# A change to a kernel

A Trainium2 kernel in raw Bass. Each change is traced through the code before it is run; then its result is given, and at the end why.

## The inputs

From the reference program:

~~~python
kernel_name = 'mk_flamingo_gated_d2_seqx_r4_71dd19'
~~~

The reference program's inputs, by name, type and shape:

~~~text
x: float32 [32, 256, 256]
ctx_1024: float32 [32, 256, 256]
g_xattn: float32 [2]
g_ffn: float32 [2]
L0_xattn_wq: float32 [256, 256]
L0_xattn_wk: float32 [256, 256]
L0_xattn_wv: float32 [256, 256]
L0_xattn_wo: float32 [256, 256]
L0_ffn_fast_b: float32 [16, 16]
L0_ffn_w_fc: float32 [1024, 256]
L0_ffn_w_proj: float32 [256, 1024]
L0_ffn_u: float32 [1024, 16]
L0_ffn_v: float32 [16, 256]
L0_ffn_gate: float32 []
L1_ffn_w1: float32 [1024, 256]
L1_ffn_b1: float32 [1024]
L1_ffn_w2: float32 [256, 1024]
L1_ffn_b2: float32 [256]
~~~

## The kernel

This version passes the check below. Parts that the changes do not touch are left out, as marked.

~~~python
from contextlib import ExitStack
import numpy as np
import concourse.bass as bass
from concourse import mybir
F32 = mybir.dt.float32
BF16 = mybir.dt.bfloat16
F16 = mybir.dt.float16
F32R = mybir.dt.float32r
I32 = mybir.dt.int32
ALU = mybir.AluOpType
ACT = mybir.ActivationFunctionType
AX = mybir.AxisListType
P = 128
NB, S, D = 32, 256, 256
NH, DH = 16, 16
F = 1024
RANK = 16
T = S // P
C = D // P
FT = F // P
EPS = 1e-5
BIG = 3.0e38
MAGIC = 12582912.0
RSQRT_SEED = float(0x5F3759DF)
HPG = 4
NG = NH // HPG
HW = P // HPG
NPAIR = 8
Q_PARTS = [0, 1, 0, 1, 2, 0]
K_PARTS = [0, 0, 1, 1, 0, 2]
MAXROW = DH * len(Q_PARTS)
ROWS = 8
NCH = S // ROWS
NBLK = 4
BW = S // NBLK
NSTEP = NCH + NBLK - 1
ND = 4
LEFT = 1024.0
class Batch:
    def __init__(self, half, p):
        self.half, self.p = half, p
        self.n = 2 * half + p
    def off(self, k):
        k += self.p
        return Batch(self.half + k // 2, k % 2)
def done(eng, sem, count, most, tick=None):
    if isinstance(count, int):
        if count <= 0:
            return
        count = min(count, most)
        eng.wait_ge(sem, count)
        return
    eng.wait_ge(sem, count)
    if tick is not None:
        eng.sem_inc(tick, 1)
class Chain:
    def __init__(self, eng, sem):
        self.eng, self.sem, self.base, self.n = eng, sem, 0, 0
    def tick(self, ins):
        self.n += 1
        ins.then_inc(self.sem, 1)
    def link(self, ins):
        self.tick(ins)
        self.hold()
    def hold(self):
        self.eng.wait_ge(self.sem, self.base + self.n)
    def tick_event(self):
        self.n += 1
        self.eng.sem_inc(self.sem, 1)
def newton_rsqrt(v, ch, x, y, a):
    ch.link(v.tensor_scalar(y.bitcast(I32), x.bitcast(I32), -0.5, RSQRT_SEED, ALU.mult, ALU.add))
    for _ in range(3):
        ch.link(v.scalar_tensor_tensor(a, y, -0.5, y, ALU.mult, ALU.mult))
        ch.link(v.tensor_tensor(a, a, x, ALU.mult))
        ch.link(v.scalar_tensor_tensor(y, a, 1.5, y, ALU.add, ALU.mult))
def attention_phase(nc, io, scr):
    with ExitStack() as ctx:
        def sb(name, shape, dt=F32):
            return ctx.enter_context(nc.sbuf_tensor(name, shape, dt))
        def sem(name):
            return ctx.enter_context(nc.semaphore(name))
# ... lines 82 to 121 left out
        s1 = [ctx.enter_context(nc.psum_tensor(f"s1_{r}", [P, T, S], F32)) for r in range(2)]
        s2 = [ctx.enter_context(nc.psum_tensor(f"s2_{r}", [P, T, S], F32)) for r in range(2)]
        oacc = ctx.enter_context(nc.psum_tensor("oacc", [P, 2, S], F32))
        wb = [ctx.enter_context(nc.psum_tensor(f"wb{r}", [P, 2, S], F32)) for r in range(3)]
        (B_TURN_X, B_KEYS, B_TURN_ON, B_PROJ, B_OUT, B_QUERIES, B_VALUES, B_TURN_Y, B_XH2, B_PRODUCTS, B_NORMS,
         B_TURN_O0, B_FC0, B_FC1, B_FC2, B_MAX, B_FC3, B_TURN_O1) = (wb[u % 3] for u in range(18))
        B_FC, B_TURN_O = (B_FC0, B_FC1, B_FC2, B_FC3), (B_TURN_O0, B_TURN_O1)
        names = ["xhat_t", "q_mm", "k_mm", "v_mm", "max_t", "o_t", "on_t", "wo_mm", "xh2_t",
                 "fc_mm", "pr_mm", "y_t", "bb_mm", "ab_mm", "s1_mm", "s2_mm", "av_mm",
                 "xT_cp", "qh_cp", "kh_cp", "vw_cp", "onT_cp", "x2T_cp", "x2_low", "low_mm", "low_cp", "low_low", "relu", "expd", "o_cp", "yT_cp", "bb_cp",
                 "dist", "aa_sum",
                 "ln1", "q_rem", "k_rem", "maxed", "max_split", "normed", "x1_res", "ln2", "x2_res", "ln3",
# ... lines 134 to 140 left out
        NQ = len(K_PARTS) + len(Q_PARTS)
# ... lines 142 to 162 left out
        def there(b):
            return not isinstance(b.n, int) or 0 <= b.n < NB
        @block.sync
        def _(sp):
            def w(s, count, most=NB):
                done(sp, e[s] if isinstance(s, str) else s, count, most, e["sp_tick"])
            def load_x(b):
                w("ln1", b.n - 1)
                sp.dma_start(xin[b.p][:], x_d[b.n].rearrange(tok, p=P)).then_inc(x_in[b.p], 16)
            def load_res(b):
                w("x1_res", b.n - 1)
                sp.dma_start(xres[b.p][:], x_d[b.n].rearrange(tok, p=P)).then_inc(xr_in[b.p], 16)
            def load_ctx(b):
                w("aa_sum", T * (b.n - 1), T * NB)
                sp.dma_start(cin[b.p][:], c_d[b.n].rearrange(tok, p=P)).then_inc(c_in[b.p], 16)
            def load_ctx_turned(b):
                w("v_mm", b.n - 1)
                sp.dma_start(cT[b.p][:], ct_d[b.n].rearrange(feat, p=P)).then_inc(cT_in[b.p], 16)
            def load_ctx_products(b):
                w("ab_mm", b.n - 1)
                sp.dma_start(cD[b.p][:], ct_d[b.n].rearrange(feat, p=P)).then_inc(cD_in[b.p], 16)
            def parts_out(b, parts, made, out, dram):
                w(made, b.n + 1)
                for half in range(2):
                    w(kq_in[1 - b.p][half], 16 * NQ * (b.off(-1).half + 1), 16 * NQ * NB)
                sp.dma_start(dram.rearrange("a (m p) t -> p (a m) t", p=P),
                             parts[:].rearrange("p a m t -> p (a m) t")).then_inc(e[out], 16)
            def stack_in(b, half, out, dram, st, order):
                w("s2_mm", NH * (b.n - 2) + NH // 2 * (half + 1), NH * NB)
                w(out, 16 * (b.n + 1), 16 * NB)
                heads = slice(NH // 2 * half, NH // 2 * (half + 1))
                for blk, part in enumerate(order):
                    sp.dma_start(st[b.p][DH * blk:DH * blk + DH, heads, :],
                                 dram[part].rearrange("(h r) t -> r h t", r=DH)[:, heads, :])\
                        .then_inc(kq_in[b.p][half], 16)
            def max_rows(b):
                w("max_split", b.n + 1)
                w("s2_mm", NH * (b.n - 1), NH * NB)
                for part in range(2):
                    sp.dma_start(qst[b.p][MAXROW + part:MAXROW + part + 1, :, :].rearrange("o h (a t) -> o (h a) t", t=P),
                                 nsp[:, part:part + 1, :].rearrange("m o t -> m o t")).then_inc(e["max_in"], 16)
            def store_x2(b):
                w("x2_res", b.n + 1)
                sp.dma_start(scr["x2"][b.n].rearrange(tok, p=P), x2[:]).then_inc(e["x2_out"], 16)
            def store_d(b):
                w("dist", b.n + 1)
                for t in range(T):
                    sp.dma_start(scr["d"].rearrange("k b (t p) c -> p t b k c", p=P)[:, t, b.n, :, :],
                                 dd[:, t, :].rearrange("p (k c) -> p k c", c=BW)).then_inc(e["d_out"], 16)
            def iteration(i):
                s, a, ct, x, z, y = i.off(1), i.off(2), i.off(3), i.off(4), i.off(-1), i.off(-2)
                if there(s):
                    stack_in(s, 1, "k_out", scr["k"], kst, K_PARTS)
                    stack_in(s, 1, "q_out", scr["q"], qst, Q_PARTS)
                if there(x):
                    load_x(x)
                if there(i):
                    load_res(i)
                    load_ctx(i)
                if there(z):
                    load_ctx_products(z)
                if there(a):
                    parts_out(a, kp, "k_parts", "k_out", scr["k"])
                if there(y):
                    store_x2(y)
                if there(ct):
                    load_ctx_turned(ct)
                if there(a):
                    parts_out(a, qp, "q_parts", "q_out", scr["q"])
                    stack_in(a, 0, "k_out", scr["k"], kst, K_PARTS)
                if there(y):
                    store_d(y)
                if there(a):
                    stack_in(a, 0, "q_out", scr["q"], qst, Q_PARTS)
                if there(s):
                    max_rows(s)
# ... lines 239 to 242 left out
        def _(pe):
            def w(s, count, most=NB):
                done(pe, e[s] if isinstance(s, str) else s, count, most)
            def transposes(dst, src):
                for c in range(C):
                    for t in range(T):
                        last = pe.transpose(dst[:, c, t * P:t * P + P], src[:, t, c * P:c * P + P], ident[:])
                return last
            def project(bank, wt, src, s):
                for m in range(C):
                    for c in range(C):
                        last = pe.matmul(bank[:, m, :], wt[:, c, m * P:m * P + P], src[:, c, :],
                                         start=(c == 0), stop=(c == C - 1))
                last.then_inc(e[s], 1)
            def turn_x(b):
                w("ln1", b.n + 1)
                w("max_split", b.n - 1), w("xT_cp", b.n)
                transposes(B_TURN_X, xhat).then_inc(e["xhat_t"], 1)
            def keys(b):
                w(cT_in[b.p], 16 * (b.half + 1), 16 * NB)
                w("relu", 4 * (b.n - 3), 4 * NB), w("kh_cp", b.n), w("k_rem", b.n)
                project(B_KEYS, wkT, cT[b.p], "k_mm")
            def turn_on(b):
                w("normed", 2 * (b.n + 1), 2 * NB)
                transposes(B_TURN_ON, on).then_inc(e["on_t"], 1)
            def proj(b, t):
                if t == 0:
                    w("sq_low", 4 * (b.n + 1), 4 * NB)
                    w("xT_cp", b.n + 5), w("max_split", b.n + 3)
                for f in range(FT):
                    pe.matmul(B_PROJ[:, t, :], r2l[:, f, t * P:t * P + P], wprT[:, f, :], start=(f == 0), stop=False)
                    last = pe.matmul(B_PROJ[:, t, :], r2h[:, f, t * P:t * P + P], wprT[:, f, :],
                                     start=False, stop=(f == FT - 1))
                if t == T - 1:
                    last.then_inc(e["pr_mm"], 1)
            def out_proj(b):
                w("onT_cp", b.n + 1)
                w("kh_cp", b.n + 4), w("k_rem", b.n + 4), w("relu", 4 * b.n, 4 * NB)
                for t in range(T):
                    for c in range(C):
                        last = pe.matmul(B_OUT[:, t, :], onT[:, c, t * P:t * P + P], woT[:, c, :],
                                         start=(c == 0), stop=(c == C - 1))
                last.then_inc(e["wo_mm"], 1)
            def queries(b):
                w("xT_cp", b.n + 1)
                w("onT_cp", b.n - 2), w("qh_cp", b.n), w("q_rem", b.n)
                project(B_QUERIES, wqT, xT, "q_mm")
            def values_proj(b):
                w("x2_res", b.n - 2)
                w(cT_in[b.p], 16 * (b.half + 1), 16 * NB)
                for t in range(T):
                    for c in range(C):
                        last = pe.matmul(B_VALUES[:, t, :], cT[b.p][:, c, t * P:t * P + P], wvT[:, c, :],
                                         start=(c == 0), stop=(c == C - 1))
                last.then_inc(e["v_mm"], 1)
            def scores1(b, lo, hi):
                for h in range(lo, hi):
                    w("maxed", NH * b.n + h - 1, NH * NB)
                    if h % (NH // 2) == 0:
                        half = h // (NH // 2)
                        w(kq_in[b.p][half], 16 * NQ * (b.half + 1), 16 * NQ * NB)
                    for t in range(T):
                        last = pe.matmul(s1[h % 2][:, t, :], qst[b.p][0:MAXROW, h, t * P:t * P + P],
                                         kst[b.p][0:MAXROW, h, :], start=True, stop=True)
                    last.then_inc(e["s1_mm"], 1)
            def max_transpose(b):
                w("maxed", NH * (b.n + 1), NH * NB)
                w("relu", 4 * (b.n - 2) + 1, 4 * NB), w("vw_cp", b.n + 1)
                pe.transpose(B_MAX[0:2 * NH, 0, 0:P], nmax[:], ident[:]).then_inc(e["max_t"], 1)
            def scores2(b, lo, hi):
                for h in range(lo, hi):
                    w("expd", NH * b.n + h - 1, NH * NB)
                    if h == 0:
                        w("max_in", 32 * (b.n + 1), 32 * NB)
                    for t in range(T):
                        last = pe.matmul(s2[h % 2][:, t, :], kst[b.p][:, h, t * P:t * P + P], qst[b.p][:, h, :],
                                         start=True, stop=True)
                    last.then_inc(e["s2_mm"], 1)
            def values(b, g):
                w("expd", NH * b.n + HPG * (g + 1), NH * NB)
                if g == 0:
                    w("vw_cp", b.n + 1)
                w("o_cp", NG * b.n + g, NG * NB)
                for t in range(T):
                    for j in range(HPG):
                        last = pe.matmul(oacc[HW * j:HW * j + HW, g % 2, :], vw[b.p][:, t, HPG * g + j, :],
                                         pt[(HPG * g + j) % (2 * HPG)][:, t, :],
                                         start=(t == 0), stop=(t == T - 1))
                last.then_inc(e["av_mm"], 1)
            def turn_o(b, half):
                w("o_cp", NG * b.n + 2 * half + 2, NG * NB)
                if half == 0:
                    w("x2T_cp", b.n), w("x2_low", b.n), w("qh_cp", b.n + 3), w("q_rem", b.n + 3)
                else:
                    w("relu", 4 * (b.n - 1) + 3, 4 * NB), w("normed", 2 * b.n + 1, 2 * NB)
                for g in range(2):
                    for t in range(T):
                        last = pe.transpose(B_TURN_O[half][:, t, g * P:g * P + P],
                                            osb[:, 2 * half + g, t * P:t * P + P], ident[:])
                last.then_inc(e["o_t"], 1)
            def turn_y(b):
                w("ln3", b.n + 1)
                w("x1_res", b.n + 2)
                transposes(B_TURN_Y, yn).then_inc(e["y_t"], 1)
            def turn_xh2(b):
                w("ln2", b.n + 1)
                w("qh_cp", b.n + 4), w("q_rem", b.n + 4)
                transposes(B_XH2, xh2).then_inc(e["xh2_t"], 1)
            def products(b):
                w("yT_cp", b.n + 1), w(cD_in[b.p], 16 * (b.half + 1), 16 * NB)
                w("vw_cp", b.n + 4)
                for t in range(T):
                    for c in range(C):
                        last = pe.matmul(B_PRODUCTS[:, t, :], cD[b.p][:, c, t * P:t * P + P], yT[:, c, :],
                                         start=(c == 0), stop=(c == C - 1))
                last.then_inc(e["ab_mm"], 1)
            def row_norms(b):
                w("y_sq", b.n + 1)
                for c in range(C):
                    last = pe.matmul(B_NORMS[:, 0, :], ones[:], ysq[:, c, :], start=(c == 0), stop=(c == C - 1))
                last.then_inc(e["bb_mm"], 1)
            def low_rank(b):
                w("x2T_cp", b.n + 1), w("x2_low", b.n + 1)
                w("x1_res", b.n + 1), w("low_low", b.n)
                for c in range(C):
                    pe.matmul(B_NORMS[:, 1, :], low1[:, c, :], x2h[:, c, :], start=(c == 0), stop=False)
                    last = pe.matmul(B_NORMS[:, 1, :], low1[:, c, :], x2l[:, c, :], start=False, stop=(c == C - 1))
                last.then_inc(e["low_mm"], 1)
            def fc(b, k):
                if k == 0:
                    w("x2T_cp", b.n + 1), w("x2_low", b.n + 1), w("low_low", b.n + 1), w("low_cp", b.n + 1)
                    w("d_part", b.n), w("vw_cp", b.n + 3)
                elif k == 1:
                    w("bb_cp", b.n)
                elif k == 2:
                    w("normed", 2 * (b.n + 1) + 1, 2 * NB)
                else:
                    w("relu", 4 * b.n + 2, 4 * NB)
                for j in range(2):
                    f = 2 * k + j
                    for c in range(C):
                        pe.matmul(B_FC[k][:, j, :], wfcT[:, c, f * P:f * P + P], x2l[:, c, :], start=(c == 0), stop=False)
                        pe.matmul(B_FC[k][:, j, :], wfcT[:, c, f * P:f * P + P], x2h[:, c, :], start=False, stop=False)
                    last = pe.matmul(B_FC[k][:, j, :], low2[:, f * P:f * P + P], lowt[:], start=False, stop=True)
                last.then_inc(e["fc_mm"], 1)
            def iteration(i):
                s, a, z, y = i.off(1), i.off(2), i.off(-1), i.off(-2)
                if there(a):
                    turn_x(a)
                    keys(a)
                if there(z):
                    turn_on(z)
                if there(s):
                    scores1(s, 0, 2)
                if there(y):
                    proj(y, 0)
                if there(s):
                    scores1(s, 2, 4)
                if there(i):
                    scores2(i, 0, 2)
                if there(y):
                    proj(y, 1)
                if there(s):
                    scores1(s, 4, 6)
                if there(i):
                    scores2(i, 2, 4)
                if there(z):
                    out_proj(z)
                if there(a):
                    queries(a)
                if there(i):
                    values(i, 0)
                    scores2(i, 4, 6)
                if there(s):
                    values_proj(s)
                    scores1(s, 6, 8)
                if there(i):
                    scores2(i, 6, 8)
                    values(i, 1)
                if there(y):
                    turn_y(y)
                if there(z):
                    turn_xh2(z)
                if there(y):
                    products(y)
                    row_norms(y)
                if there(z):
                    low_rank(z)
                if there(i):
                    scores2(i, 8, 10)
                if there(s):
                    scores1(s, 8, 10)
                if there(i):
                    turn_o(i, 0)
                if there(z):
                    fc(z, 0)
                if there(i):
                    scores2(i, 10, 12)
                if there(s):
                    scores1(s, 10, 12)
                if there(z):
                    fc(z, 1)
                if there(i):
                    scores2(i, 12, 14)
                if there(s):
                    scores1(s, 12, 14)
                if there(i):
                    values(i, 2)
                    scores2(i, 14, 16)
                if there(s):
                    scores1(s, 14, 16)
                if there(z):
                    fc(z, 2)
                if there(i):
                    values(i, 3)
                if there(s):
                    max_transpose(s)
                if there(z):
                    fc(z, 3)
                if there(i):
                    turn_o(i, 1)
            run(iteration, pe)
        @block.scalar
        def _(act):
            def w(s, count, most=NB):
                done(act, e[s] if isinstance(s, str) else s, count, most)
            def xT_copy(b):
                w("xhat_t", b.n + 1), w("q_mm", b.n)
                act.activation(xT[:], B_TURN_X[:], ACT.Copy).then_inc(e["xT_cp"], 1)
            def kh_copy(b):
                w("k_mm", b.n + 1), w("k_out", 16 * b.n, 16 * NB)
                act.activation(kp[:, 0, :, :], B_KEYS[:], ACT.Copy).then_inc(e["kh_cp"], 1)
            def qh_copy(b):
                w("q_mm", b.n + 1), w("q_out", 16 * b.n, 16 * NB)
                act.activation(qp[:, 0, :, :], B_QUERIES[:], ACT.Copy, scale=1.0 / 16).then_inc(e["qh_cp"], 1)
            def middle_part(b, rem, r, parts, s):
                w(rem, b.n + 1)
                act.activation(parts[:, 1, :, :], r[:], ACT.Copy).then_inc(e[s], 1)
            def onT_copy(b):
                w("on_t", b.n + 1), w("wo_mm", b.n)
                act.activation(onT[:], B_TURN_ON[:], ACT.Copy).then_inc(e["onT_cp"], 1)
            def values_copy(b):
                w("v_mm", b.n + 1), w("av_mm", NG * (b.n - 1), NG * NB)
                for t in range(T):
                    last = act.activation(vw[b.p][:, t, :, 0:DH], B_VALUES[:, t, :].rearrange("p (h m) -> p h m", m=DH),
                                          ACT.Copy)
                last.then_inc(e["vw_cp"], 1)
            def exps(b, lo, hi):
                for h in range(lo, hi):
                    w("s2_mm", NH * b.n + h + 1, NH * NB)
                    w("av_mm", NG * b.n + h // HPG - 1, NG * NB)
                    act.activation(pt[h % (2 * HPG)][:], s2[h % 2][:], ACT.Exp).then_inc(e["expd"], 1)
            def copy_group(b, g):
                w("av_mm", NG * b.n + g + 1, NG * NB)
                w("o_t", 2 * (b.n - 1) + g // 2 + 1, 2 * NB)
                act.activation(osb[:, g, :], oacc[:, g % 2, :], ACT.Copy).then_inc(e["o_cp"], 1)
            def yT_copy(b):
                w("y_t", b.n + 1), w("ab_mm", b.n), w("y_sq", b.n)
                act.activation(yT[:], B_TURN_Y[:], ACT.Copy).then_inc(e["yT_cp"], 1)
            def xh2_copy(b):
                w("xh2_t", b.n + 1), w("fc_mm", 4 * b.n, 4 * NB)
                act.activation(x2h[:], B_XH2[:], ACT.Copy).then_inc(e["x2T_cp"], 1)
            def low_copy(b):
                w("low_mm", b.n + 1), w("fc_mm", 4 * b.n, 4 * NB)
                act.activation(lowt[:], B_NORMS[:, 1, :], ACT.Copy).then_inc(e["low_cp"], 1)
            def bb_copy(b):
                w("bb_mm", b.n + 1), w("low_mm", b.n + 2), w("d_part", b.n)
                act.activation(bbs[:], B_NORMS[:, 0, :], ACT.Copy).then_inc(e["bb_cp"], 1)
            def relu(b, k):
                w("fc_mm", 4 * b.n + k + 1, 4 * NB)
                w("squared", 4 * b.n + k - 1, 4 * NB)
                for j in range(2):
                    last = act.activation(rl[:, k % 2, j, :], B_FC[k][:, j, :], ACT.Relu,
                                          scale=fscl[:, 2 * k + j:2 * k + j + 1])
                last.then_inc(e["relu"], 1)
                w("relu", 4 * b.n + k + 1, 4 * NB)
                if k == 0:
                    w("pr_mm", b.n)
                act.activation(r2h[:, 2 * k:2 * k + 2, :], rl[:, k % 2], ACT.Square).then_inc(e["sq_high"], 1)
            def ctx_squares(b):
                w(c_in[b.p], 16 * (b.half + 1), 16 * NB)
                w("dist", b.n - 1)
                for t in range(T):
                    w("aa_sum", T * b.n + t, T * NB)
                    act.activation(junk[:], cin[b.p][:, t, :], ACT.Square, accum_out=aa[b.p][:, t:t + 1])\
                        .then_inc(e["aa_sum"], 1)
            def distance(b):
                w("d_part", b.n + 1), w("d_out", 16 * T * b.n, 16 * T * NB)
                w("aa_sum", T * (b.n + 1), T * NB)
                for t in range(T):
                    last = act.activation(dd[:, t, :], dt_[:, t, :], ACT.Relu, bias=aa[b.p][:, t:t + 1])
                last.then_inc(e["dist"], 1)
            def iteration(i):
                s, a, z, y = i.off(1), i.off(2), i.off(-1), i.off(-2)
                if there(a):
                    xT_copy(a)
                    kh_copy(a)
                if there(z):
                    onT_copy(z)
                if there(a):
                    middle_part(a, "k_rem", kr, kp, "k_parts_mid")
                if there(z):
                    ctx_squares(z)
                if there(i):
                    exps(i, 0, 4)
                if there(a):
                    qh_copy(a)
                if there(i):
                    copy_group(i, 0)
                    exps(i, 4, 6)
                if there(a):
                    middle_part(a, "q_rem", qr, qp, "q_parts_mid")
                if there(s):
                    values_copy(s)
                if there(i):
                    exps(i, 6, 8)
                    copy_group(i, 1)
                if there(y):
                    yT_copy(y)
                if there(z):
                    xh2_copy(z)
                if there(y):
                    bb_copy(y)
                if there(z):
                    low_copy(z)
                if there(i):
                    exps(i, 8, 10)
                if there(z):
                    relu(z, 0)
                if there(y):
                    distance(y)
                if there(i):
                    exps(i, 10, 12)
                if there(z):
                    relu(z, 1)
                if there(i):
                    exps(i, 12, 14)
                    copy_group(i, 2)
                    exps(i, 14, 16)
                if there(z):
                    relu(z, 2)
                if there(i):
                    copy_group(i, 3)
                if there(z):
                    relu(z, 3)
            run(iteration, act)
        @block.vector
        def _(v):
            sc, nc_ = Chain(v, e["stats_chain"]), Chain(v, e["norm_chain"])
            def w(s, count, most=NB):
                done(v, e[s] if isinstance(s, str) else s, count, most)
            def stats(src, slot):
                for t in range(T):
                    sc.tick(v.bn_stats(ln_st[:, T * slot + t, :], src[:, t, :]))
            def aggregate(lo, hi):
                sc.hold()
                sc.tick_event()
                for col in range(T * lo, T * hi):
                    sc.tick(v.bn_aggr(ln_mv[:, col, :], ln_st[:, col, :]))
                sc.hold()
            def apply_norm(dst, src, s, slot):
                for t in range(T):
                    col = T * slot + t
                    last = v.tensor_scalar(dst[:, t, :], src[:, t, :], ln_mv[:, col, 0:1],
                                           ln_y[:, col:col + 1], ALU.subtract, ALU.mult)
                last.then_inc(e[s], 1)
            def x_stats(b):
                w(x_in[b.p], 16 * (b.half + 1), 16 * NB)
                stats(xin[b.p], 0)
            def ln1(b):
                w("xhat_t", b.n)
                apply_norm(xhat, xin[b.p], "ln1", 0)
            def split_max(b):
                w("max_t", b.n + 1), w("max_in", 32 * b.n, 32 * NB)
                sc.link(v.tensor_copy(nsp[:, 0, :], B_MAX[0:2 * NH, 0, 0:P]))
                v.tensor_tensor(nsp[:, 1, :], B_MAX[0:2 * NH, 0, 0:P], nsp[:, 0, :], ALU.subtract)\
                    .then_inc(e["max_split"], 1)
            def k_remainder(b):
                w("k_mm", b.n + 1), w("kh_cp", b.n + 1), w("k_parts", b.n)
                v.tensor_tensor(kr[:], B_KEYS[:], kp[:, 0, :, :], ALU.subtract).then_inc(e["k_rem"], 1)
            def q_remainder(b):
                w("q_mm", b.n + 1), w("qh_cp", b.n + 1), w("q_parts", b.n)
                v.scalar_tensor_tensor(qr[:], B_QUERIES[:], 1.0 / 16, qp[:, 0, :, :], ALU.mult, ALU.subtract)\
                    .then_inc(e["q_rem"], 1)
            def residual1(b):
                w("wo_mm", b.n + 1), w(xr_in[b.p], 16 * (b.half + 1), 16 * NB)
                w("x2_res", b.n - 1)
                v.scalar_tensor_tensor(x1[b.p][:], B_OUT[:], gates[:, 0:1], xres[b.p][:], ALU.mult, ALU.add)\
                    .then_inc(e["x1_res"], 1)
                w("x1_res", b.n + 1)
                stats(x1[b.p], 1)
            def ln2(b):
                w("xh2_t", b.n)
                apply_norm(xh2, x1[b.p], "ln2", 1)
            def low_squares(b, k):
                w("squared", 4 * b.n + k + 1, 4 * NB), w("sq_high", 4 * b.n + k + 1, 4 * NB)
                if k == 0:
                    w("pr_mm", b.n)
                v.tensor_tensor(r2l[:, 2 * k:2 * k + 2, :], r2[:], r2h[:, 2 * k:2 * k + 2, :], ALU.subtract)\
                    .then_inc(e["sq_low"], 1)
            def low_half(b):
                w("xh2_t", b.n + 1), w("x2T_cp", b.n + 1), w("fc_mm", 4 * b.n, 4 * NB)
                v.tensor_tensor(x2l[:], B_XH2[:], x2h[:], ALU.subtract).then_inc(e["x2_low"], 1)
            def low_rank_half(b):
                w("low_mm", b.n + 1), w("low_cp", b.n + 1)
                for q in (1, 3):
                    rows = slice(32 * q, 32 * q + 32)
                    last = v.tensor_tensor(lowt[rows, :], B_NORMS[rows, 1, :], lowt[rows, :], ALU.subtract)
                last.then_inc(e["low_low"], 1)
            def residual2(b):
                w("pr_mm", b.n + 1), w("x2_out", 16 * b.n, 16 * NB)
                nc_.link(v.tensor_tensor(x2[:], B_PROJ[:], gpr[:], ALU.mult))
                v.tensor_tensor(x2[:], x2[:], x1[b.p][:], ALU.add)\
                    .then_inc(e["x2_res"], 1)
                w("x2_res", b.n + 1)
                stats(x2, 2)
            def ln3(b):
                w("y_t", b.n)
                apply_norm(yn, x2, "ln3", 2)
            def maxima(b, lo, hi):
                for h in range(lo, hi):
                    w("s1_mm", NH * b.n + h + 1, NH * NB)
                    if h == 0:
                        w("max_t", b.n)
                    v.tensor_reduce(nmax[:, T * h:T * h + T], s1[h % 2][:], AX.X, ALU.max, negate=True)\
                        .then_inc(e["maxed"], 1)
            def distance_part(b):
                w("ab_mm", b.n + 1), w("bb_cp", b.n + 1), w("dist", b.n)
                for t in range(T):
                    last = v.scalar_tensor_tensor(dt_[:, t, :], B_PRODUCTS[:, t, :], -2.0, bbs[:], ALU.mult, ALU.add)
                last.then_inc(e["d_part"], 1)
            def normalise(b, half):
                w("o_t", 2 * b.n + half + 1, 2 * NB), w("normed", 2 * b.n + half, 2 * NB)
                o = B_TURN_O[half][:].rearrange("p t (h m) -> p t h m", m=HW)
                nc_.link(v.reciprocal(rs[:], o[:, :, :, DH]))
                w("on_t", b.n)
                v.tensor_tensor(on[:, :, half * P:half * P + P].rearrange("p t (h m) -> p t h m", m=DH),
                                o[:, :, :, 0:DH], rs[:].unsqueeze(3).broadcast_to((P, T, NH // 2, DH)), ALU.mult)\
                    .then_inc(e["normed"], 1)
            def iteration(i):
                s, a, nx, z, y = i.off(1), i.off(2), i.off(3), i.off(-1), i.off(-2)
                if there(a):
                    k_remainder(a)
                if there(nx):
                    x_stats(nx)
                if there(s):
                    maxima(s, 0, 4)
                if there(y):
                    residual2(y)
                if there(s):
                    maxima(s, 4, 6)
                if there(z):
                    residual1(z)
                slots = [k for k, b in enumerate((nx, z, y)) if there(b)]
                if slots:
                    aggregate(slots[0], slots[-1] + 1)
                    c = slice(T * slots[0], T * (slots[-1] + 1))
                    vv, yy, aa_ = ln_v[:, c], ln_y[:, c], ln_a[:, c]
                    nc_.link(v.tensor_scalar(vv, ln_mv[:, c, 1], EPS, None, ALU.add))
                    newton_rsqrt(v, nc_, vv, yy, aa_)
                if there(y):
                    ln3(y)
                if there(z):
                    ln2(z)
                if there(a):
                    q_remainder(a)
                if there(nx):
                    ln1(nx)
                if there(s):
                    maxima(s, 6, 8)
                if there(z):
                    low_half(z)
                    low_rank_half(z)
                if there(y):
                    distance_part(y)
                if there(s):
                    maxima(s, 8, 10)
                if there(i):
                    normalise(i, 0)
                if there(s):
                    maxima(s, 10, 12)
                if there(z):
                    low_squares(z, 0)
                if there(s):
                    maxima(s, 12, 14)
                if there(z):
                    low_squares(z, 1)
                if there(s):
                    maxima(s, 14, 16)
                    split_max(s)
                if there(z):
                    low_squares(z, 2)
                if there(i):
                    normalise(i, 1)
                if there(z):
                    low_squares(z, 3)
            run(iteration, v, (sc, nc_))
        @block.gpsimd
        def _(pool):
            def w(s, count, most=NB):
                done(pool, e[s], count, most, e["pool_tick"])
            def parts(b, made, r, pt_):
                w(made + "_mid", b.n + 1)
                pool.tensor_tensor(pt_[:, 2, :, :], r[:], pt_[:, 1, :, :], ALU.subtract).then_inc(e[made], 1)
            def squares(b):
                for k in range(4):
                    w("relu", 4 * b.n + k + 1, 4 * NB)
                    w("sq_low", 4 * b.n + k, 4 * NB)
                    pool.tensor_tensor(r2[:], rl[:, k % 2], rl[:, k % 2], ALU.mult)\
                        .then_inc(e["squared"], 1)
            def y_squares(b):
                w("yT_cp", b.n + 1), w("bb_mm", b.n)
                pool.tensor_tensor(ysq[:], yT[:], yT[:], ALU.mult).then_inc(e["y_sq"], 1)
            def iteration(i):
                a, z, y = i.off(2), i.off(-1), i.off(-2)
                if there(a):
                    parts(a, "k_parts", kr, kp)
                    parts(a, "q_parts", qr, qp)
                if there(y):
                    y_squares(y)
                if there(z):
                    squares(z)
            run(iteration, pool)
def setup_weights(nc, io, o):
    with ExitStack() as ctx:
        def sb(name, shape, dt=F32):
            return ctx.enter_context(nc.sbuf_tensor(name, shape, dt))
        def sem(name):
            return ctx.enter_context(nc.semaphore(name))
# ... lines 772 to 779 left out
        ps = [ctx.enter_context(nc.psum_tensor(f"su{r}", [P, 4 * P], F32)) for r in range(6)]
# ... lines 781 to 814 left out
        def _(act):
            act.wait_ge(small, 96)
            act.activation(o["gates"][:], gin[:, 0:4], ACT.Tanh).then_inc(tanhd, 1)
            act.wait_ge(tanhd, 1)
# ... lines 819 to 910 left out
def alignment_phase(nc, io, scr, vin, vout):
    with ExitStack() as ctx:
        def sb(name, shape, dt=F32):
            return ctx.enter_context(nc.sbuf_tensor(name, shape, dt))
        def sem(name):
            return ctx.enter_context(nc.semaphore(name))
# ... lines 917 to 929 left out
        gate = [ctx.enter_context(nc.psum_tensor(f"gate{p}", [P, ROWS, BW], F32)) for p in range(2)]
        diff = [ctx.enter_context(nc.psum_tensor(f"diff{p}", [P, ROWS, BW], F32)) for p in range(2)]
        ps = [ctx.enter_context(nc.psum_tensor(f"pp{r}", [P, 512], F32)) for r in range(4)]
# ... lines 933 to 939 left out
        def live(s):
            return [k for k in range(NBLK) if 0 <= s - k < NCH]
        def quad(k):
            return slice(NB * k, NB * k + NB)
        def loaded(s):
            return 16 * sum(len(live(x)) for x in range(s % ND, s + 1, ND))
        def stored(s):
            return 16 * sum(len(live(x)) for x in range(s % 2, s + 1, 2))
        @block.sync
        def _(sp):
            def load(s):
                if s >= ND:
                    sp.wait_ge(chained, s - ND + 1)
                for k in live(s):
                    lo = (s - k) * ROWS
                    sp.dma_start(dist[s % ND][quad(k), :, :], scr["d"][k, :, lo:lo + ROWS, :]).then_inc(d_in[s % ND], 16)
            def store(s):
                sp.wait_ge(stepped, s + 1)
                for k in live(s):
                    lo = (s - k) * ROWS
                    sp.dma_start(steps[:, lo:lo + ROWS, k * BW:k * BW + BW], step[s % 2][quad(k), :, :])\
                        .then_inc(g_in[s % 2], 16)
# ... lines 962 to 993 left out
            def root(s):
                act.wait_ge(d_in[s % ND], loaded(s))
                act.activation(dist[s % ND][:], dist[s % ND][:], ACT.Sqrt).then_inc(rooted, 1)
            def exchange(s):
                act.wait_ge(chained, s + 1)
                for k in range(NBLK - 1):
                    last = act.activation(cost[1 - s % 2][quad(k + 1), :, 0:1], cost[s % 2][quad(k), :, BW:BW + 1], ACT.Copy)
                last.then_inc(exchanged, 1)
            def carry_on(s):
                act.wait_ge(lasted, s + 1)
                for k in range(NBLK - 1):
                    last = act.activation(carry[1 - s % 2][quad(k + 1), :], far[s % 2][quad(k), :, BW - 1], ACT.Copy)
                last.then_inc(carried, 1)
            def evacuate(s):
                act.wait_ge(diffed, s + 1)
                if s >= 2:
                    act.wait_ge(g_in[s % 2], stored(s - 2))
                act.activation(step[s % 2][:], diff[s % 2][:], ACT.Copy, bias=1.0, scale=0.5).then_inc(stepped, 1)
# ... lines 1012 to 1025 left out
            def gates_of(s):
                q = s % 2
                pe.wait_ge(flags, s + 1)
                if s >= 2:
                    pe.wait_ge(lasted, s - 1)
                pe.matmul(gate[q][:], one16[:], diag[q][:], start=True, stop=False)
                pe.matmul(gate[q][:], left16[:], left[q][:], start=False, stop=True).then_inc(gated, 1)
            def differences(s):
                q = s % 2
                pe.wait_ge(lasted, s + 1)
                if s >= 1:
                    pe.wait_ge(carried, s)
                if s >= 2:
                    pe.wait_ge(stepped, s - 1)
                pe.matmul(diff[q][:], neg16[:], far[q][:], start=True, stop=False)
                pe.matmul(diff[q][:, :, 1:BW], one16[:], far[q][:, :, 0:BW - 1], start=False, stop=False)
                pe.matmul(diff[q][:, :, 0], one16[:], carry[q][:], start=False, stop=True).then_inc(diffed, 1)
# ... lines 1043 to 1060 left out
            def top(s):
                q = s % 2
                v.wait_ge(gated, s + 1)
                if s >= 1:
                    v.wait_ge(carried, s)
                v.scalar_tensor_tensor(gate[q][:, :, 0], carry[q][:], 2.0, gate[q][:, :, 0], ALU.add, ALU.min)\
                    .then_inc(topped, 1)
            def last_up(s):
                q = s % 2
                v.wait_ge(topped, s + 1)
                if s >= 2:
                    v.wait_ge(diffed, s - 1)
                v.tensor_tensor_scan(far[q][:].rearrange("p r c -> p (r c)"), adds[:].rearrange("p r c -> p (r c)"),
                                     gate[q][:].rearrange("p r c -> p (r c)"), 0.0, ALU.add, ALU.min).then_inc(lasted, 1)
# ... lines 1075 to 1121 left out
def last_layer_phase(nc, io, scr, vin, vout, out):
    with ExitStack() as ctx:
        def sb(name, shape, dt=F32):
            return ctx.enter_context(nc.sbuf_tensor(name, shape, dt))
        def sem(name):
            return ctx.enter_context(nc.semaphore(name))
# ... lines 1128 to 1155 left out
        pe_x = ctx.enter_context(nc.psum_tensor("pe_x", [P, T, D], F32))
        pt_x = ctx.enter_context(nc.psum_tensor("pt_x", [P, C + 1, S], BF16))
        ph = [ctx.enter_context(nc.psum_tensor(f"ph{t}", [P, F], F32)) for t in range(T)]
        pt_h = ctx.enter_context(nc.psum_tensor("pt_h", [P, FT, P], BF16))
        po = ctx.enter_context(nc.psum_tensor("po", [P, T, D], F32))
# ... lines 1161 to 1170 left out
        FIRST, LAST = -6, NB + 2
        def there(n):
            return 0 <= n < NB
        @block.sync
        def _(sp):
            def w(s, count):
                if count > 0:
                    sp.wait_ge(e[s], count)
            def load(n):
                w("expand", n - 2)
                sp.dma_start(cx[n % 3][:], io["ctx_1024"][n].rearrange(tok, p=P)).then_inc(cx_in[n % 3], 16)
                w("x3_res", n - 2)
                sp.dma_start(x2[n % 3][:], scr["x2"][n].rearrange(tok, p=P)).then_inc(x2_in[n % 3], 16)
            def store(n):
                w("x4_res", n + 1)
                sp.dma_start(out[n].rearrange(tok, p=P), xo[n % 2][:]).then_inc(o_out[n % 2], 16)
# ... lines 1187 to 1195 left out
            def w(s, count):
                if count > 0:
                    pe.wait_ge(e[s], count)
            def expand(n):
                w("masked", n + 1), w("x3_res", n)
                pe.wait_ge(cx_in[n % 3], 16 * (n // 3 + 1))
                for j in range(T):
                    for t in range(T):
                        last = pe.matmul(pe_x[:, j, :], mask[n % 2][:, t, j * P:j * P + P], cx[n % 3][:, t, :],
                                         start=(t == 0), stop=(t == T - 1))
                last.then_inc(e["expand"], 1)
            def turn_x(n):
                w("x_round", n + 1), w("inv_parts", n + 1), w("xqT_cp", n)
                for c in range(C + 1):
                    for t in range(T):
                        last = pe.transpose(pt_x[:, c, t * P:t * P + P], xq[:, t, c * P:c * P + P], identb[:])
                last.then_inc(e["xq_t"], 1)
            def hidden(n):
                w("xqT_cp", n + 1)
                for t in range(T):
                    w("gelu", 2 * (n - 1) + t + 1)
                    for j in range(2):
                        for c in range(C + 1):
                            last = pe.matmul(ph[t][:, 512 * j:512 * j + 512], xqT[:, c, t * P:t * P + P],
                                             w1T[:, c, 512 * j:512 * j + 512], start=(c == 0), stop=(c == C))
                    last.then_inc(e["h_mm"], 1)
            def turn_h(n, t):
                w("h_round", 2 * n + t + 1), w("hqT_cp", 2 * n + t)
                for f in range(FT):
                    last = pe.transpose(pt_h[:, f, :], hq[n % 2][t][:, f * P:f * P + P], identb[:])
                last.then_inc(e["hq_t"], 1)
            def output(n):
                w("x4_res", n)
                for t in range(T):
                    w("hqT_cp", 2 * n + t + 1)
                    for f in range(FT):
                        last = pe.matmul(po[:, t, :], hqT[t][:, f, :], w2T[:, f, :], start=(f == 0), stop=(f == FT - 1))
                last.then_inc(e["o_mm"], 1)
# ... lines 1234 to 1248 left out
            def w(s, count):
                if count > 0:
                    act.wait_ge(e[s], count)
            def gelu(n, t):
                w("h_mm", 2 * n + t + 1), w("h_scaled", 2 * (n - 2) + t + 1)
                act.activation(gl[n % 2][t][:], ph[t][:], ACT.Gelu, scale=backx[n % 4][:, t:t + 1])\
                    .then_inc(e["gelu"], 1)
            def squares(n, t):
                w("gelu", 2 * n + t + 1), w("squares", 2 * (n - 1) + t + 1)
                w("h_scaled", 2 * (n - 1))
                act.activation(sq[t][:], gl[n % 2][t][:], ACT.Square, accum_out=ssum[n % 2][:, t:t + 1])\
                    .then_inc(e["squares"], 1)
            def distance(n):
                w("masked", n - 1)
                for t in range(T):
                    last = act.activation(apart[n % 2][:, t, :], iota[:], ACT.Square, bias=mid[:, t, n:n + 1])
                last.then_inc(e["distance"], 1)
            def round_x(n):
                w("x_scaled", n + 1), w("xq_t", n)
                act.activation(xq[:, :, 0:D], xr[:], ACT.Copy, bias=-MAGIC).then_inc(e["x_round"], 1)
            def xqT_copy(n):
                w("xq_t", n + 1), w("h_mm", 2 * n)
                act.activation(xqT[:], pt_x[:], ACT.Copy).then_inc(e["xqT_cp"], 1)
            def hqT_copy(n, t):
                w("hq_t", 2 * n + t + 1), w("o_mm", n)
                act.activation(hqT[t][:], pt_h[:], ACT.Copy).then_inc(e["hqT_cp"], 1)
# ... lines 1275 to 1297 left out
            def w(s, count):
                if count > 0:
                    pool.wait_ge(e[s], count)
            def bias(n):
                w("x3_res", n + 1), w("x4_res", n - 5)
                for t in range(T):
                    last = pool.tensor_tensor(x3b[n % 6][:, t, :], x3[:, t, :], b2[:], ALU.add)
                last.then_inc(e["x3_bias"], 1)
            def inverse_parts(n):
                w("x_factors", n + 1), w("xq_t", n)
                hi, mid_, lo = xq[:, :, D:D + 3], xq[:, :, D + 3:D + 5], xq[:, :, D + 5]
                pc.link(pool.tensor_scalar(inv[:], q0[n % 2][:, 0:T], wback[:, 0:1], None, ALU.mult))
                pc.link(pool.tensor_copy(hi, inv[:].unsqueeze(2).broadcast_to((P, T, 3))))
                pc.link(pool.tensor_tensor(rest[:, 0, :], inv[:], xq[:, :, D], ALU.subtract))
                pc.link(pool.tensor_copy(mid_, rest[:, 0, :].unsqueeze(2).broadcast_to((P, T, 2))))
                pc.link(pool.tensor_tensor(rest[:, 1, :], rest[:, 0, :], xq[:, :, D + 3], ALU.subtract))
                pool.tensor_copy(lo, rest[:, 1, :]).then_inc(e["inv_parts"], 1)
            def round_h(n, t):
                w("h_scaled", 2 * n + t + 1), w("hq_t", 2 * (n - 2) + t + 1)
                pool.tensor_scalar(hq[n % 2][t][:], hr_[t][:], -MAGIC, 1.0, ALU.add, ALU.mult)\
                    .then_inc(e["h_round"], 1)
# ... lines 1319 to 1331 left out
            def w(s, count):
                if count > 0:
                    v.wait_ge(e[s], count)
            def path_mask(n, t):
                w("distance", n + 1)
                if t == 0:
                    w("expand", n - 1)
                ins = v.tensor_scalar(mask[n % 2][:, t, :], apart[n % 2][:, t, :], reach[:, t, n:n + 1], None, ALU.is_le)
                if t == T - 1:
                    ins.then_inc(e["masked"], 1)
            def residual(n):
                w("expand", n + 1), w("x3_bias", n)
                v.wait_ge(x2_in[n % 3], 16 * (n // 3 + 1))
                v.scalar_tensor_tensor(x3[:], pe_x[:], gates[:, 1:2], x2[n % 3][:], ALU.mult, ALU.add)\
                    .then_inc(e["x3_res"], 1)
            def stats(n, t):
                w("x3_res", n + 1)
                ce.tick(v.bn_stats(st[:, t, :], x3[:, t, :]))
            def aggregate(n):
                ce.hold()
                for t in range(T):
                    ce.tick(v.bn_aggr(mv[:, t, :], st[:, t, :]))
            def centre(n, t):
                ce.tick(v.tensor_scalar(xc[n % 2][:, t, :], x3[:, t, :], mv[:, t, 0:1], None, ALU.subtract))
            def x_variance(n):
                ce.tick(v.tensor_scalar(var[n % 2][:, 0:T], mv[:, :, 1], 1.0 + EPS, EPS * EPS, ALU.mult, ALU.add))
            def x_maxima(n):
                ce.hold()
                ce.tick(v.tensor_reduce(amax[n % 2][:, 0:T], xc[n % 2][:], AX.X, ALU.max, apply_absolute_value=True))
            def h_maxima(n):
                for t in range(T):
                    w("gelu", 2 * n + t + 1)
                    fa.tick(v.tensor_reduce(amax[n % 2][:, T + t:T + t + 1], gl[n % 2][t][:], AX.X, ALU.max,
                                            apply_absolute_value=True))
                w("squares", 2 * (n + 1))
                fa.tick(v.tensor_scalar(var[n % 2][:, T:2 * T], ssum[n % 2][:], 1.0 / F, EPS, ALU.mult, ALU.add))
            def output(n, t):
                w("x3_bias", n + 1), w("o_mm", n + 1)
                if n >= 2:
                    v.wait_ge(o_out[n % 2], 16 * (n // 2))
                ins = v.scalar_tensor_tensor(xo[n % 2][:, t, :], po[:, t, :], backh[n % 4][:, t:t + 1],
                                             x3b[n % 6][:, t, :], ALU.mult, ALU.add)
                if t == T - 1:
                    ins.then_inc(e["x4_res"], 1)
            def scale_x(n):
                w("x_round", n)
                for t in range(T):
                    last = v.tensor_scalar(xr[:, t, :], xc[n % 2][:, t, :], q[n % 2][:, t:t + 1], MAGIC, ALU.mult, ALU.add)
                last.then_inc(e["x_scaled"], 1)
            def scale_h(n):
                for t in range(T):
                    w("h_round", 2 * (n - 1) + t + 1)
                    v.tensor_scalar(hr_[t][:], gl[n % 2][t][:], q[n % 2][:, T + t:T + t + 1], MAGIC, ALU.mult, ALU.add)\
                        .then_inc(e["h_scaled"], 1)
# ... lines 1386 to 1484 left out
def setup_last_weights(nc, io, o):
    with ExitStack() as ctx:
        def sb(name, shape, dt=F32):
            return ctx.enter_context(nc.sbuf_tensor(name, shape, dt))
        def sem(name):
            return ctx.enter_context(nc.semaphore(name))
# ... lines 1491 to 1496 left out
        ps = [ctx.enter_context(nc.psum_tensor(f"sl{r}", [P, P], BF16)) for r in range(2)]
        tot = ctx.enter_context(nc.psum_tensor("tot", [P, 512], F32))
# ... lines 1499 to 1535 left out
        def _(act):
            act.wait_ge(loaded, 80)
            act.activation(o["gates"][:], gin[:], ACT.Tanh).then_inc(tanhd, 1)
            act.wait_ge(tanhd, 1)
# ... lines 1540 to 1566 left out
        def _(pe):
            pe.wait_ge(consts, 1)
            pe.wait_ge(summed, 1)
            pe.matmul(tot[:, 0:2], ones[:], part[:], start=True, stop=True).then_inc(totals, 1)
            pe.wait_ge(quant, 1)
            for k, (src, _) in enumerate(jobs):
                if k >= 2:
                    pe.wait_ge(copied, k - 1)
                pe.transpose(ps[k % 2][:], src, o["identb"][:]).then_inc(turned, 1)
def build(nc, io, out):
    scr = {
        "q": nc.dram_tensor("q_parts_dram", (3, D, S), BF16).ap(),
        "k": nc.dram_tensor("k_parts_dram", (3, D, S), BF16).ap(),
        "x2": nc.dram_tensor("x2_dram", (NB, S, D), F32).ap(),
        "d": nc.dram_tensor("dist_dram", (NBLK, NB, S, BW), F32).ap(),
    }
    attention_phase(nc, io, scr)
    with nc.sbuf_tensor("vin", [P, T, NB], F32) as vin, nc.sbuf_tensor("vout", [P, T, NB], F32) as vout:
        alignment_phase(nc, io, scr, vin, vout)
        last_layer_phase(nc, io, scr, vin, vout, out)
_TURNED = ['L0_xattn_wq', 'L0_xattn_wk', 'L0_xattn_wv', 'L0_xattn_wo', 'L0_ffn_fast_b']
_INS = ['x', 'ctx_1024', 'g_xattn', 'g_ffn', 'L0_xattn_wq', 'L0_xattn_wk', 'L0_xattn_wv', 'L0_xattn_wo',
        'L0_ffn_fast_b', 'L0_ffn_w_fc', 'L0_ffn_w_proj', 'L0_ffn_u', 'L0_ffn_v', 'L0_ffn_gate',
        'L1_ffn_w1', 'L1_ffn_b1', 'L1_ffn_w2', 'L1_ffn_b2']
def kernel(**inputs):
# ... lines 1592 to 1597 left out
    for name in _INS:
# ... lines 1599 to 1604 left out
        io[name] = nc.dram_tensor(f"in_{name}_dram", a.shape, _mybir.dt.from_np(a.dtype), kind="ExternalInput").ap()
    turned = _np.ascontiguousarray(_np.swapaxes(inputs['ctx_1024'], 1, 2))
    arrays["in_ctx_T_dram"] = turned
    io["ctx_T"] = nc.dram_tensor("in_ctx_T_dram", turned.shape, _mybir.dt.from_np(turned.dtype),
                                 kind="ExternalInput").ap()
    out = nc.dram_tensor("out_0_dram", (NB, S, D), F32, kind="ExternalOutput").ap()
# ... lines 1611 to 1614 left out
~~~

## The check

Each version is built for the chip and then run in the instruction-level simulator with its race detector on. The run must end, and the outputs must be finite and agree with the reference within bounds. A version can fail by a data race, a semaphore race, a deadlock, NaN or inf, wrong values, a read of memory that it has not written, or a refusal by the build. The simulator fills memory that was never written with NaN and refuses most reads of bytes that still belong to an earlier tile.

## Change 1, to the kernel above

~~~diff
--- before.py
+++ after.py
@@ -370,7 +370,7 @@
                 last.then_inc(e["low_mm"], 1)
             def fc(b, k):
                 if k == 0:
-                    w("x2T_cp", b.n + 1), w("x2_low", b.n + 1), w("low_low", b.n + 1), w("low_cp", b.n + 1)
+                    w("x2T_cp", b.n + 1), w("x2_low", b.n + 1)
                     w("d_part", b.n), w("vw_cp", b.n + 3)
                 elif k == 1:
                     w("bb_cp", b.n)
@@ -383,6 +383,8 @@
                     for c in range(C):
                         pe.matmul(B_FC[k][:, j, :], wfcT[:, c, f * P:f * P + P], x2l[:, c, :], start=(c == 0), stop=False)
                         pe.matmul(B_FC[k][:, j, :], wfcT[:, c, f * P:f * P + P], x2h[:, c, :], start=False, stop=False)
+                    if f == 0:
+                        w("low_low", b.n + 1), w("low_cp", b.n + 1)
                     last = pe.matmul(B_FC[k][:, j, :], low2[:, f * P:f * P + P], lowt[:], start=False, stop=True)
                 last.then_inc(e["fc_mm"], 1)
             def iteration(i):
@@ -561,10 +563,10 @@
                     yT_copy(y)
                 if there(z):
                     xh2_copy(z)
+                if there(z):
+                    low_copy(z)
                 if there(y):
                     bb_copy(y)
-                if there(z):
-                    low_copy(z)
                 if there(i):
                     exps(i, 8, 10)
                 if there(z):
@@ -644,7 +646,7 @@
                 w("xh2_t", b.n + 1), w("x2T_cp", b.n + 1), w("fc_mm", 4 * b.n, 4 * NB)
                 v.tensor_tensor(x2l[:], B_XH2[:], x2h[:], ALU.subtract).then_inc(e["x2_low"], 1)
             def low_rank_half(b):
-                w("low_mm", b.n + 1), w("low_cp", b.n + 1)
+                w("low_mm", b.n + 1), w("low_cp", b.n + 1), w("bb_cp", b.n)
                 for q in (1, 3):
                     rows = slice(32 * q, 32 * q + 32)
                     last = v.tensor_tensor(lowt[rows, :], B_NORMS[rows, 1, :], lowt[rows, :], ALU.subtract)
~~~

### Trace

1. The hunks.
 - `fc`, k == 0: `low_low` and `low_cp` leave the opening waits; `x2T_cp`, `x2_low`, `d_part` and `vw_cp` stay. Bank wb[0] (B_FC0 is u = 12).
 - `fc`, inner loop: both waits return under `if f == 0`, ahead of the matmul that reads `lowt`.
 - ACT iteration: `low_copy(z)` moves ahead of `bb_copy(y)`. Both read B_NORMS, u = 10, wb[1]; they write `lowt` and `bbs`.
 - `low_rank_half`: a wait `w("bb_cp", b.n)` is added on Vector.

2. Early `fc` matmuls, operands. Could they read `x2h` or `x2l` too soon? `w("x2T_cp", b.n + 1), w("x2_low", b.n + 1)` still precede them. `lowt` is read only by `low2[:, f * P:f * P + P], lowt[:]`. With k = 0, j = 0, f is 0, so the moved waits stand before the first such matmul; f = 1 to 7 follow on the same queue. The read after write on `lowt` is closed.

3. Early `fc` matmuls, destination. Up to four of them (c = 0, 1) may write wb[0] before `low_low`. Who else may still be in wb[0]? Its preceding uses are B_VALUES (u = 6) and B_PRODUCTS (u = 9).
 - Take z = 5, i = 6, y = 4, s = 7. `w("vw_cp", b.n + 3)` is 8, which is `values_copy(7)`. `w("d_part", b.n)` is 5, which is `distance_part(4)`, the reader of B_PRODUCTS.
 - First trip with z: i = 1, z = 0, y = -1. `d_part` has count 0 and returns, and no products ran; `vw_cp` 3 covers `values_copy(2)`.
 - Last: z = 31, i = 32, y = 30. `d_part` is 31; `vw_cp` 34 is capped to 32.
 The DVE read in `low_rank_half` is of wb[1], another bank. No collision in wb[0].

4. Accumulation across the new wait. The j = 0 group opens with start at c = 0 and closes with the `low2` matmul; only waits are inserted. No other matmul enters B_FC0 meanwhile, and the j = 1 start comes after j = 0 is complete. The Trainium skill's PSUM page says a first_mm clears the written bits of the whole bank without clearing its data, so the completed j = 0 sums survive.

5. ACT swap, deadlock. Does `low_copy(z)` now wait for something `bb_copy(y)` had to release? It needs `low_mm` z+1 and `fc_mm` 4z. `low_rank(z)` needs `xh2_copy(z)` (earlier on ACT), `low_half(z)` (earlier on DVE than the new wait), `x1_res`, and `low_low` z from the previous iteration. `fc_mm` 4z is also previous.
 `bb_copy(y)` already waited `low_mm` y+2 = z+1. Its `d_part` y.n comes from the previous DVE iteration. Therefore neither copy needs `low_rank_half(z)`, and that instruction can safely wait on both.

6. Bank wb[1], ACT against DVE. Formerly `low_cp` came after `bb_copy(y)` in ACT order; now it may arrive while `bb_copy(y)` still reads. The Trainium skill on PSUM says even two reads by different engines in one bank and quadrant collide. `low_rank_half` reads `B_NORMS[rows, 1, :]`, the same bank.
 The added count is b.n: for z = 5 it is 5, and `bb_copy(4)` is the fifth increment. For z = 0 there is no `bb_copy(-1)` and count 0 returns. For z = 31 it is 31, from `bb_copy(30)`. The increments come from ACT alone, so no other one can satisfy the wait. That access pair is ordered.

7. Bank wb[1], PE writers that leaned on `low_cp` implying `bb_cp`. `row_norms(y)` and `low_rank(z)` precede both copies, since both wait `low_mm` z+1. The next wb[1] writer is `fc(z, 1)`: it has `w("bb_cp", b.n)`, and PE has already passed `low_low` and `low_cp` inside `fc(z, 0)`. The intervening `turn_o(i, 0)` uses wb[2]; score matmuls use s1 and s2. At i = 33, z is absent and `bb_copy(31)` waits `low_mm` 33 capped to 32; no printed later PE step of that iteration enters wb[1].

8. SBUF consumers. `bbs` is rewritten only after `d_part` y.n, and `distance_part(y)` waits `bb_cp` y+1. `lowt` rows are rewritten by DVE after `low_cp` z+1. `lowt` is refilled after `fc_mm` 4z, so all earlier readers are finished.

9. The loop machinery in `run` is left out. The new wait uses an existing `e` semaphore that Vector already awaits in `distance_part`, and the same kind of count expression, so nothing printed shows a new requirement there.

10. Forecast: no fault was met. The riskiest new overlap is `low_rank_half(z)` against `bb_copy(y)` in wb[1], and `w("bb_cp", b.n)` closes it; the early B_FC0 writes are closed by `d_part` and `vw_cp`. A pass is expected.

Verdict before the run: it passes the check (chance of passing: 93 in 100).

### Result

The version passed the check. It also gave the right result on a Trainium2 chip.

## Why change 1 passed

A near version failed with a data race:

~~~text
PsumBankConflict: PSUM bank conflict (core 0): DVE READ(wb1) and the earlier Activation READ(wb1) both use PSUM bank 6, partitions 32-63, and nothing orders them: the earlier instruction is Activation instruction #108 and engine DVE is only synchronized with Activation instructions through #107.
Prior Instruction I-4650 : ACT Activation wait:S[low_mm]>=2 out=[dt.float32@bbs_set:[[256, 128], [1, 256]]] in=[dt.float32@wb1_set:[[512, 128], [1, 256]], 0, 1, 0] func=ActivationFunctionType.Copy  update:S[bb_cp]++1
[cut]
~~~

From that version to this one:

~~~diff
--- before.py
+++ after.py
@@ -647,5 +647,5 @@
                 v.tensor_tensor(x2l[:], B_XH2[:], x2h[:], ALU.subtract).then_inc(e["x2_low"], 1)
             def low_rank_half(b):
-                w("low_mm", b.n + 1), w("low_cp", b.n + 1)
+                w("low_mm", b.n + 1), w("low_cp", b.n + 1), w("bb_cp", b.n)
                 for q in (1, 3):
                     rows = slice(32 * q, 32 * q + 32)
~~~

The most exposed place is wb[1], where `B_NORMS` holds both halves. `bb_copy(y)` reads `B_NORMS[:, 0, :]` on ACT, and `low_rank_half(z)` reads `B_NORMS[rows, 1, :]` on Vector. The columns differ, but the bank and the partitions are shared.

Before the change, ACT issued `bb_copy(y)` and then `low_copy(z)`, so the wait on `low_cp` also covered `bb_copy(y)`. After the swap, `low_cp` reaches its count with `bb_copy(y)` still to come. The added `w("bb_cp", b.n)` replaces the lost order: with z = y + 1, count b.n is the increment of `bb_copy(y)`.

The near version differs only by that wait. Its message names I-4650, which writes `bbs` with `wait:S[low_mm]>=2`: `bb_copy(0)`, as `w("low_mm", b.n + 2)` shows. Vector was synchronised through ACT #107 only, one short of #108. Partitions 32-63 fit q = 1, so the Vector read is likely `low_rank_half(1)`.

The deciding rule, in the message and in the Trainium skill's PSUM page, is that two engines may not access one bank and quadrant unordered, reads included. The skill reports collisions for ScalarE-read against VectorE-read on trn2; the near version on a chip is not run.

The early `fc` matmuls are safe because `d_part` and `vw_cp` still stand ahead of them and `lowt` is awaited at f = 0.

The trace in hindsight. Step 6 decided it: it found the read pair in wb[1], cited the rule that reads collide, and matched count 5 to `bb_copy(4)`.

Step 2 is false in "`lowt` is read only by `low2[:, f * P:f * P + P], lowt[:]`": `low_rank_half` also reads `lowt[rows, :]`. The slip costs nothing, since that read follows the `low_cp` wait, and step 8 covers later refills.

The recounted figures in steps 3, 5, 6 and 7 hold. Step 9 touches the left-out `run`; the pass leaves no doubt there for the version run.

To carry over. When two instructions on one engine swap places, check each wait elsewhere that relied on the later one's semaphore to cover the earlier one too, and include read-read pairs of different engines in one PSUM bank and quadrant.
